# A change to a kernel

A Trainium2 kernel in raw Bass. Each change is traced through the code before it is run; then its result is given, and at the end why.

## The inputs

The reference program's inputs, by name, type and shape:

~~~text
L0_attn_x: float32 [2, 1024, 128]
L0_attn_q_w: float32 [128, 128]
L0_attn_q_b: float32 [128]
L0_attn_k_w: float32 [128, 128]
L0_attn_k_b: float32 [128]
L0_attn_v_w: float32 [128, 128]
L0_attn_v_b: float32 [128]
L0_attn_out_w: float32 [128, 128]
L0_attn_out_b: float32 [128]
L0_attn_proj: float32 [32, 8]
L0_attn_gamma: float32 [128]
L0_attn_beta: float32 [128]
L0_ffn_norm_w: float32 [128]
L0_ffn_wq: float32 [128, 2048]
L0_ffn_keys: float32 [8, 32, 2, 128]
L0_ffn_expert_down: float32 [1024, 128]
L0_ffn_expert_up: float32 [1024, 128]
L1_attn_Wq: float32 [128, 128]
L1_attn_Wk: float32 [128, 128]
L1_attn_Wv: float32 [128, 128]
L1_attn_Wo: float32 [128, 128]
L1_ffn_gate_w: float32 [15, 128]
L1_ffn_fc1_w: float32 [15, 256, 128]
L1_ffn_fc1_b: float32 [15, 256]
L1_ffn_geglu_mult: float32 [15, 128]
L1_ffn_fc2_w: float32 [15, 128, 128]
L1_ffn_fc2_b: float32 [15, 128]
L1_ffn_s_fc1_w: float32 [512, 128]
L1_ffn_s_fc1_b: float32 [512]
L1_ffn_s_geglu_mult: float32 [256]
L1_ffn_s_fc2_w: float32 [128, 256]
L1_ffn_s_fc2_b: float32 [128]
L2_attn_Wq: float32 [2, 128, 128]
L2_attn_Wk: float32 [128, 128]
L2_attn_Wv: float32 [128, 128]
L2_attn_Wo: float32 [128, 256]
L2_ffn_router_weight: float32 [32, 128]
L2_ffn_e_score_bias: float32 [32]
L2_ffn_gate_up_proj: float32 [32, 128, 128]
L2_ffn_down_proj: float32 [32, 128, 64]
L2_ffn_shared_gate_w: float32 [128, 128]
L2_ffn_shared_up_w: float32 [128, 128]
L2_ffn_shared_down_w: float32 [128, 128]
L3_attn_Wq: float32 [128, 1024]
L3_attn_Wk: float32 [128, 1024]
L3_attn_Wv: float32 [128, 1024]
L3_attn_Wg: float32 [128, 1024]
L3_attn_Wa: float32 [128, 16]
L3_attn_ba: float32 [16]
L3_attn_Wo: float32 [1024, 128]
L3_attn_gn_w: float32 [1024]
L3_attn_gn_b: float32 [1024]
L3_ffn_w_gate: float32 [352, 128]
L3_ffn_w_up: float32 [352, 128]
L3_ffn_w_down: float32 [128, 352]
~~~

## The kernel

This version passes the check below. Parts that the changes do not touch are left out, as marked.

~~~python
from contextlib import ExitStack
from itertools import zip_longest
import numpy as np
import concourse.bass as bass
from concourse import mybir
FP32 = mybir.dt.float32
FP32R = mybir.dt.float32r
BF16 = mybir.dt.bfloat16
I32 = mybir.dt.int32
ALU = mybir.AluOpType
ACT = mybir.ActivationFunctionType
AX = mybir.AxisListType
P = 128
B = 2
T = 1024
NT = B * T // P
CT = T // P
GT = 4
# ... lines 19 to 48 left out
""")
COUNTERS = """
# ... lines 51 to 57 stand in the diff
    stored
"""
class Signal:
    def __init__(self, sem):
        self.sem = sem
        self.base = 1
    def at(self, n):
        return self.base + n
    def passed(self, n):
        self.base += n
class Core:
    def __init__(self, nc, ctx):
# ... lines 70 to 83 left out
        self.measured = False
        self.ident = self.keep("ident", [P, P])
# ... lines 86 to 89 left out
        self.comb_dram = nc.dram_tensor("comb_dram", (PART, B * T), FP32, kind="Internal").ap()
        self.banks = ctx.enter_context(nc.psum_tensor("bank", [P, 8, 512], FP32))
        self.bank = [self.banks[:, i, :] for i in range(8)]
    def keep(self, name, shape, dt=FP32):
        return self.ctx.enter_context(self.nc.sbuf_tensor(name, shape, dt))
    def scratch(self, ctx, name, shape, dt=FP32):
        self.names += 1
# ... lines 97 to 121 stand in the diff
                if i % 2 and c is not x_in:
                    act.sem_inc(c.sem, 1)
        @block.vector
        def _(dve):
            for i, c in enumerate(k.counters[names[0]] for names in k.signals):
                if i % 2 == 0 and c is not x_in:
                    dve.sem_inc(c.sem, 1)
        @block.gpsimd
        def _(pool):
            nc.gpsimd.memset(k.ones[:], 1.0)
            nc.gpsimd.drain()
            nc.gpsimd.affine_select(k.ident[:], k.ones[:], pattern=[[1, P]], base=0, channel_multiplier=-1,
# ... lines 134 to 139 stand in the diff
        nc.vector.bn_stats(k.stats[:, t, :], k.x[:, t, :])
    nc.vector.drain()
    for t in tiles:
        nc.vector.bn_aggr(k.mv[:, t, :], k.stats[:, t, :])
    nc.vector.drain()
# ... lines 145 to 148 left out
        self.k, self.rms_eps, self.measured = k, rms_eps, k.measured
        k.measured = False
# ... lines 151 to 212 left out
    def passed(self, turn=True, act=NG, dve=NT - NG):
        self.var_ready.passed(self.roots)
        self.std_ready.passed(self.roots)
        self.affine.passed(1)
        self.xn_ready.passed(dve)
        self.xn_ready_act.passed(act)
        self.transposed.passed(NG * turn)
        self.copied.passed(NG * turn)
# ... lines 221 to 224 left out
        block = ctx.enter_context(nc.Block())
        @block.sync
        def _(sp):
            if load is not None:
                load(sp)
        @block.vector
        def _(dve):
            n.vector(dve)
        @block.tensor
        def _(pe):
            if turn:
                n.tensor(pe)
        @block.scalar
        def _(act):
            n.scales(act)
            for g in range(NG if turn else 0):
                n.copy_turned(act, g)
    n.passed(turn)
PK_H, PK_K, PK_TOP = 8, 32, 16
# ... lines 244 to 255 left out
class ProductKeys:
    def __init__(self, k, ctx, x_dram, wqT, keysT, downT, up, norm_w):
        nc = k.nc
        self.simw = k.scratch(ctx, "pk_simw", [P, 2 * PK_H * PK_K])
        self.down = k.scratch(ctx, "pk_down", [P, PK_E])
# ... lines 261 to 314 stand in the diff
    nc = k.nc
# ... lines 316 to 319 left out
    (sim, sim_out, sim_high, sim_low, sim_t, sim_t_out, best_ready, second, cand_ready, sums, sums_out, masked,
     paired, combined, added_out, hidden, gelu, weighted, product, product_out, rest_found,
     least_ready, added, below, last_paired, last_added, last_weighted) = [k.counter(n) for n in names]
# ... lines 323 to 328 left out
        n_ = pk.normed if scaled_before else Norm(k, ctx, RMS_EPS)
# ... lines 330 to 345 left out
        block = ctx.enter_context(nc.Block())
        @block.sync
        def _(sp):
            if load is not None:
                load(sp)
# ... lines 351 to 726 left out
    k.measured = True
# ... lines 728 to 741 left out
PART = P // 2
# ... lines 743 to 757 left out
class ExpertInputs:
# ... lines 759 to 765 left out
        self.loaded = k.counter("loaded_" + m.tag)
# ... lines 767 to 769 left out
    def load(self, sp):
# ... lines 771 to 784 left out
        for sig in self.units_in:
# ... lines 786 to 795 left out
def experts_ffn(k, ew, load_next=None):
# ... lines 797 to 809 left out
     rounded, hidden, down, down_out, turned, added, stored) = [k.counter(n) for n in names]
# ... lines 811 to 823 left out
    with ExitStack() as ctx:
# ... lines 825 to 836 left out
        block = ctx.enter_context(nc.Block())
# ... lines 838 to 846 left out
        def _(sp):
            def store_comb(g):
                sp.wait_ge(comb_out.sem, comb_out.at(g + 1))
                sp.dma_start(k.comb_dram[0:C, group_of(g)], comb_rows[0:C, g % 2, :]).then_inc(stored.sem, 16)
            def spread_comb(i):
                g, u = divmod(i, U)
                if u == 0:
                    sp.wait_ge(stored.sem, stored.at(16 * (g + 1)))
                if i >= COMB_SLOTS:
                    sp.wait_ge(weighted.sem, weighted.at(i - COMB_SLOTS + 1))
                for h in range(m.halves):
                    rows = slice(h * P // m.halves, (h + 1) * P // m.halves)
                    c = u * m.halves + h
                    sp.dma_start(comb[rows, i % COMB_SLOTS, :], k.comb_dram[c:c + 1, group_of(g)]
                                 .to_broadcast([P // m.halves, 512])).then_inc(comb_in[i % COMB_SLOTS].sem, 16)
            store_comb(0)
            for i in range(ALL):
                if i in STORE:
                    store_comb(STORE[i])
                spread_comb(i)
                if i == U // 2 and load_next is not None:
                    load_next(sp)
        @block.gpsimd
        def _(pool):
            def leave_low(u):
                pool.wait_ge(w_high.sem, w_high.at(u + 1))
                nc.gpsimd.tensor_tensor(low[:, u, :], raw[:, u, 0:3 * P], high[:, u, :].bitcast(FP32),
                                        ALU.subtract).then_inc(w_low_pool.sem, 1)
            def split_hidden(i):
                pool.wait_ge(rounded.sem, rounded.at(i + 1))
                nc.gpsimd.tensor_tensor(hid_low[:, i % HB, :], hid[:, i % HB, :], hid_high[:, i % HB, :].bitcast(FP32),
                                        ALU.subtract).then_inc(hidden.sem, 1)
            pool.wait_ge(copied.sem, copied.at(1))
            nc.gpsimd.memset(tok[:], 0.0).then_inc(cleared.sem, 1)
            EARLY = POOL_UNITS // 2
            if new:
                for u in range(EARLY):
                    leave_low(u)
            for i in range(ALL):
                if new and EARLY + i < POOL_UNITS:
                    leave_low(EARLY + i)
                split_hidden(i)
# ... lines 889 to 1206 left out
    for sig in (var_ready, std_ready, affine, cleared):
        sig.passed(1)
    for sig in (logits, shifted, exped):
        sig.passed(2)
    for sig in (xn_ready_act, transposed, copied, x_rounded, x_low_ready, comb_ready, comb_t, comb_out, down_out, turned,
                added):
        sig.passed(NG)
    stored.passed(16 * NG)
    for slot, sig in enumerate(comb_in):
# ... lines 1216 to 1220 left out
    for sig in (gate_done, up_done, gated, product, weighted, rounded, hidden, down):
        sig.passed(ALL)
    k.measured = True
FV_H, FV_D, FV_M = 16, 8, 32
FV_G = P // FV_M
FV_GR = FV_H // FV_G
FV_V = P // FV_G
FV_LN_EPS = 1e-6
def favor_attention(k, a):
# ... lines 1230 to 1237 left out
    H, D, M, G, V, NGR = FV_H, FV_D, FV_M, FV_G, FV_V, FV_GR
    SLOTS = 3
    with ExitStack() as ctx:
        n_ = Norm(k, ctx)
# ... lines 1242 to 1246 left out
        log_scale, own = s("log_scale", [P, 1]), s("own", [P, G])
# ... lines 1248 to 1258 left out
        rows = ((vb, "fv_vb"), (ob, "fv_ob"), (gamma, "fv_gamma"), (beta, "fv_beta"))
        n_loads, n_rows = 16 * len(loads), 16 * len(rows)
        rows_loaded = k.counter("rows_loaded")
        block = ctx.enter_context(nc.Block())
        bank = k.bank
# ... lines 1264 to 1270 left out
        part = lambda h: slice(h * M, (h + 1) * M)
        LAST = CT - 1
        turned = lambda n: n - n // CT
        ENDS = (4, 8, 12, 14, 16)
        BEGINS = (0,) + ENDS[:-1]
        POOLED = len(ENDS) - 1
        @block.sync
        def _(sp):
            for to, name in loads:
                sp.dma_start(to[:], a[name]).then_inc(loaded.sem, 16)
            for to, name in rows:
                sp.dma_start(to[:], a[name].to_broadcast([P, P])).then_inc(rows_loaded.sem, 16)
        @block.gpsimd
        def _(pool):
# ... lines 1285 to 1293 left out
            def finish(i):
                tiles = slice(BEGINS[i], ENDS[i])
# ... lines 1296 to 1607 left out
    k.measured = True
# ... lines 1609 to 1613 left out
    for sig in (var_ready, std_ready, rstd_ready):
        sig.passed(len(ENDS))
    final.passed(POOLED)
    for sig in (v_ps, v_out):
        sig.passed(NG)
    for sig in (proj, squared, maps, features):
        sig.passed(2 * NG)
    for sig in (scores, masked, sums, sums_out, sums_tok, attn, attn_t, attn_t_out, out, res, val_set):
        sig.passed(NT)
    for sig in (k_tok, k_tok_out, state_ps, state_new):
        sig.passed(NT - B)
PO_H, PO_D = 16, 8
PO_EPS = 1e-6
def position_attention(k, a):
# ... lines 1628 to 1630 left out
    loaded, x_t, x_t_out, qkv, qkv_out, prod_ready, weights, weighted, attn_t, attn_t_out, out, added = [
        k.counter(n) for n in names]
    H, D = PO_H, PO_D
# ... lines 1634 to 1636 left out
        n_ = Norm(k, ctx)
# ... lines 1638 to 1643 left out
        block = ctx.enter_context(nc.Block())
        bank = k.bank
# ... lines 1646 to 1652 left out
        def _(sp):
            sp.dma_start(w[:], a["po_w"]).then_inc(loaded.sem, 16)
            sp.dma_start(wo[:], a["po_wo"]).then_inc(loaded.sem, 16)
            sp.dma_start(angle[:], a["po_angle"]).then_inc(loaded.sem, 16)
        @block.gpsimd
        def _(pool):
            def multiply(c):
                pool.wait_ge(qkv_out.sem, qkv_out.at(c + 1))
                if c >= 2:
                    pool.wait_ge(weights.sem, weights.at(c - 1))
                q, key = qk[:, c % QK, :, 0:P], qk[:, c % QK, :, P:2 * P]
                nc.gpsimd.tensor_tensor(prod[:, c % 2], q.unsqueeze(2).to_broadcast([P, B, B, P]),
                                        key.unsqueeze(1).to_broadcast([P, B, B, P]), ALU.mult).then_inc(prod_ready.sem, 1)
            def weigh(c):
                pool.wait_ge(weights.sem, weights.at(c + 1))
                if c >= 2:
                    pool.wait_ge(attn_t.sem, attn_t.at(c - 1))
                nc.gpsimd.tensor_tensor(weighted_v[:, c % 2].rearrange("p a j (h d) -> p a (j h) d", d=D),
                                        sim[:, c % 2].rearrange("p a j h -> p a (j h)").unsqueeze(3)
                                        .to_broadcast([P, B, B * H, D]),
                                        v[:, c % QK].rearrange("p j (h d) -> p (j h) d", d=D).unsqueeze(1)
                                        .to_broadcast([P, B, B * H, D]), ALU.mult).then_inc(weighted.sem, 1)
            for c in range(CT + 1):
                if c < CT:
                    multiply(c)
                if c >= 1:
                    weigh(c - 1)
# ... lines 1680 to 1725 left out
        def _(act):
            def read_x(c):
                act.wait_ge(x_t.sem, x_t.at(c + 1))
                nc.scalar.copy(xT(c), x_ps(c)).then_inc(x_t_out.sem, 1)
            def read(c):
                act.wait_ge(qkv.sem, qkv.at(c + 1))
                if c >= QK:
                    act.wait_ge(weighted.sem, weighted.at(c - QK + 1))
                nc.scalar.activation(qk[:, c % QK], qkv_ps(c)[:, :, 0:2 * P], ACT.Relu)
                nc.scalar.copy(v[:, c % QK], qkv_ps(c)[:, :, 2 * P:3 * P]).then_inc(qkv_out.sem, 1)
            def read_turned(c):
                act.wait_ge(attn_t.sem, attn_t.at(c + 1))
                if c >= 2:
                    act.wait_ge(out.sem, out.at(c - 1))
                nc.scalar.copy(at_T[:, c % 2].rearrange("p b d -> p (b d)"), attn_ps).then_inc(attn_t_out.sem, 1)
            n_.roots_of(act)
            read_x(0)
            read_x(1)
            for c in range(CT + 2):
                if c < CT:
                    read(c)
                if c >= 2:
                    read_turned(c - 2)
                if c + 2 < CT:
                    read_x(c + 2)
# ... lines 1751 to 1790 left out
    n_.passed(turn=False, act=0, dve=NT)
    loaded.passed(48)
    for sig in (x_t, x_t_out, qkv, qkv_out, prod_ready, weights, weighted, attn_t, attn_t_out, out, added):
        sig.passed(CT)
    k.measured = True
RO_H = 2
ROPE_BASE = 10000.0
def rope_attention(k, a, f4):
# ... lines 1799 to 1805 left out
    H, R = RO_H, RO_H + 1
    SCALE = float(P) ** -0.5
    with ExitStack() as ctx:
# ... lines 1809 to 1814 left out
        rot, part = s("rot", [P, R, T]), s("part", [P, 2, 512])
# ... lines 1816 to 1821 left out
        def load(sp):
# ... lines 1823 to 1829 left out
        norm(k, load=load)
        block = ctx.enter_context(nc.Block())
        bank = k.bank
# ... lines 1833 to 1836 left out
        def _(pool):
            f4.clear(pool)
            nc.gpsimd.drain()
            nc.gpsimd.memset(zeros[:], 0.0)
            nc.gpsimd.tensor_copy(ident16[:], k.ident[:])
            nc.gpsimd.drain()
            nc.gpsimd.affine_select(mask16[:], zeros[:], pattern=[[-1, P]], base=0, channel_multiplier=1,
                                    compare_op=ALU.is_ge, fill=-BIG).then_inc(set_up.sem, 1)
            with pool.Fori(0, B) as b:
                pool.wait_ge(v_ps.sem, v_ps.at(b))
                nc.gpsimd.tensor_copy(xb[:], k.xnT[:, bass.ts(b, T)]).then_inc(x_in.sem, 1)
            f4.round(pool)
# ... lines 1849 to 1969 left out
        def _(dve):
            f4.find_scales(dve)
            dve.wait_ge(first_in.sem, first_in.at(32))
            with dve.Fori(0, B) as b:
                n = 0
                for half in range(2):
                    if half == 1:
                        dve.wait_ge(rest_in.sem, rest_in.at(64))
                    cols = slice(half * 512, (half + 1) * 512)
# ... lines 1979 to 2040 left out
    for sig in (x_in, v_ps, v_out):
        sig.passed(B)
    for sig in (proj, turned):
        sig.passed(B * 2 * R)
    for sig in (scores, maxed, exped, probs_t, low_out, summed, normed):
        sig.passed(B * U)
    high_out.passed(B * HIGH)
    for sig in (out_t, out_t_out, out, added):
# ... lines 2049 to 2110 left out
class Fp4Weights:
    def __init__(self, k, ctx, a):
        nc = k.nc
        self.up = k.scratch(ctx, "f4_up", [P, 2, F4_I])
        self.down = k.scratch(ctx, "f4_down", [P, 3, P])
        self.rows = k.scratch(ctx, "f4_rows", [P, 2, 3, P])
        self.cols = k.scratch(ctx, "f4_cols", [P, F4_I])
        self.k, self.dram, self.loaded = k, a, k.counter("f4_loaded")
    def load(self, sp):
# ... lines 2120 to 2128 left out
    def find_scales(self, dve):
        nc, loaded, cleared, scaled = self.k.nc, self.loaded, self.k.counter("f4_cleared"), self.k.counter("f4_scaled")
# ... lines 2131 to 2143 left out
    def round(self, pool):
        nc, scaled, rounded = self.k.nc, self.k.counter("f4_scaled"), self.k.counter("f4_rounded")
# ... lines 2146 to 2170 left out
        for c, (at, n) in enumerate(F4_CHUNKS):
# ... lines 2172 to 2178 left out
        for c, (at, n) in enumerate(F4_CHUNKS):
            nc.scalar.copy(self.down[0:n, c, :], k.bank[2][0:n, c * P:(c + 1) * P])
    def passed(self):
        self.loaded.passed(16 * 7)
        for name, n in (("f4_cleared", 1), ("f4_scaled", 2), ("f4_rounded", 2), ("f4_turned", 1)):
            self.k.counter(name).passed(n)
def fp4_ffn(k, f4, out_dram=None):
    nc, last, stored = k.nc, out_dram is not None, k.counter("stored")
# ... lines 2187 to 2189 left out
        k.counter(n) for n in names]
    S = 2
# ... lines 2192 to 2195 left out
    with ExitStack() as ctx:
        s = lambda name, shape: k.scratch(ctx, "f4_" + name, shape)
        n_ = Norm(k, ctx)
# ... lines 2199 to 2203 left out
        block = ctx.enter_context(nc.Block())
        bank = k.bank
# ... lines 2206 to 2208 left out
        def _(sp):
            if last:
                for i in range(NS):
                    tiles = slice(i * S, (i + 1) * S)
                    sp.wait_ge(added.sem, added.at(i + 1))
                    sp.dma_start(out_dram.rearrange("b (c p) d -> p (b c) d", p=P)[:, tiles, :],
                                 k.x[:, tiles, :]).then_inc(stored.sem, 16)
                sp.wait_ge(stored.sem, stored.at(16 * NS))
# ... lines 2217 to 2391 left out
    k.measured = not last
    n_.passed(turn=False, act=NT - ON_DVE, dve=0)
    for sig in (x_up, x_rounded, x_t, x_copied, x_peaked):
# ... lines 2395 to 2397 left out
    for sig in (h_up, h_t, out, added, h_peaked):
        sig.passed(NS)
    for sig in (products, gated, hidden, h_t_out):
        sig.passed(S * NS)
DE_H, DE_D = 16, 64
DE_PAIRS = DE_H // 2
# ... lines 2404 to 2416 left out
def decay_heads(k, a, x_parts, values, stats):
    nc = k.nc
    D, NP, H = DE_D, DE_PAIRS, DE_H
    NU = NP * NG
# ... lines 2421 to 2423 left out
    (loaded, x_high, x_low, wv_high_ready, wv_low_ready, tables, logits, absolute, soft, alpha_ready, cum, diff, decays,
     cols_ready, rows_ps, rows_act, rows_dve, v_ps, v_act, v_dve, rest_ready) = [k.counter(n) for n in names]
# ... lines 2426 to 2428 left out
    (qk_loaded, w_high_ready, w_low_ready, proj, half, qk_ready, query_decay, scaled, k_tok, k_tok_out, v_decayed, scores,
     exponents, exped, weighted, state_ps, states, o_ps_ready, o_out) = [k.counter(n) for n in names]
    names = ("do_loaded", "do_wg_high", "do_wg_low", "do_moments", "do_means", "do_var", "do_std", "do_gates_ps", "do_gates",
             "do_gated", "do_out", "do_added")
# ... lines 2433 to 2439 stand in the diff
        n_ = Norm(k, ctx)
# ... lines 2441 to 2444 left out
        z, az, ln, la = [s(n, [P, NT * H]) for n in ("z", "az", "ln", "la")]
# ... lines 2446 to 2455 stand in the diff
        kT, qs = s("k", [P, 2, 512]), s("qs", [P, 3, 512])
# ... lines 2457 to 2460 left out
        st = s("states", [P, B, CT, P])
        G = NP * B
# ... lines 2463 to 2472 left out
        block = ctx.enter_context(nc.Block())
        bank = k.bank
        query_ps, key_ps, score_ps, o_ps, state_bank = bank[0], bank[1], bank[2:4], bank[6], bank[7]
# ... lines 2476 to 2479 left out
        place = lambda n: (*divmod(n, NG), GROUPS[n % NG])
        @block.sync
        def _(sp):
            sp.dma_start(wa[:], a["de_wa"]).then_inc(loaded.sem, 16)
            sp.dma_start(ba[:], a["de_ba"].to_broadcast([P, H])).then_inc(loaded.sem, 16)
            sp.dma_start(wv[:], a["de_wv"]).then_inc(loaded.sem, 16)
# ... lines 2486 to 2492 stand in the diff
            sp.dma_start(gn_w, a["de_gn_w"]).then_inc(out_loaded.sem, 16)
            sp.dma_start(gn_b, a["de_gn_b"]).then_inc(out_loaded.sem, 16)
            sp.dma_start(mean_w, a["de_mean"]).then_inc(out_loaded.sem, 16)
            def spread_sums(n):
# ... lines 2497 to 2504 stand in the diff
            for n in range(NU):
                spread_sums(n)
        @block.gpsimd
        def _(pool):
            pool.wait_ge(n_.xn_ready.sem, n_.xn_ready.at(NT - NG))
# ... lines 2510 to 2520 stand in the diff
            def split_weights(p):
                pool.wait_ge(w_high_ready.sem, w_high_ready.at(p + 1))
                nc.gpsimd.tensor_tensor(w_low[:, p % 2, :], w[:, p, :], w_high[:, p % 2, :].bitcast(FP32),
                                        ALU.subtract).then_inc(w_low_ready.sem, 1)
            def decay_values(n):
                p, q, g = place(n)
                if n >= 2:
                    pool.wait_ge(state_ps.sem, state_ps.at(n - 1))
                nc.gpsimd.tensor_tensor(
# ... lines 2530 to 2532 left out
                    ALU.mult).then_inc(v_decayed.sem, 1)
# ... lines 2534 to 2545 left out
            nc.gpsimd.tensor_tensor(wv_low[:], wg, wv_high[:].bitcast(FP32), ALU.subtract).then_inc(wg_low_ready.sem, 1)
        @block.tensor
        def _(pe):
# ... lines 2549 to 2559 left out
            def turn_decays():
                pe.wait_ge(cols_ready.sem, cols_ready.at(1))
# ... lines 2562 to 2566 left out
            def project_values(t):
# ... lines 2568 to 2574 left out
                for c in range(2):
# ... lines 2576 to 2581 left out
                    half_w = slice(c * 512, (c + 1) * 512)
                    multiply_parts(nc, value_banks[m % 3][:], [part[:, tokens] for part in x_parts],
                                   (wv_high[:, half_w], wv_low[:, half_w])).then_inc(v_ps.sem, 1)
            def project_query(n):
                p, q, g = place(n)
# ... lines 2587 to 2593 stand in the diff
                p, q, g = place(n)
                if n >= 1:
                    pe.wait_ge(k_tok_out.sem, k_tok_out.at(n))
                multiply_parts(nc, key_ps[:], (w_high[:, p % 2, P:2 * P], w_low[:, p % 2, P:2 * P]),
                               [part[:, g * 512:(g + 1) * 512] for part in x_parts]).then_inc(proj.sem, 1)
            def turn_keys(n):
                pe.wait_ge(qk_ready.sem, qk_ready.at(2 * n + 2))
# ... lines 2601 to 2611 stand in the diff
                for j in range(GT):
                    at = slice(j * P, (j + 1) * P)
                    for h in range(2):
                        own = slice(h * D, (h + 1) * D)
                        ins = nc.tensor.matmul(score_ps[h][:, at], kT[own, n % 2, at], qf[own, n % 2, at], start=True,
                                               stop=True)
                ins.then_inc(scores.sem, 1)
            def state_sums(n):
                pe.wait_ge(k_tok_out.sem, k_tok_out.at(n + 1))
                pe.wait_ge(v_decayed.sem, v_decayed.at(n + 1))
                if n >= 1:
                    pe.wait_ge(states.sem, states.at(n))
# ... lines 2624 to 2628 left out
                ins.then_inc(state_ps.sem, 1)
            def attend(n):
                p, q, g = place(n)
                if n >= 1:
                    pe.wait_ge(o_out.sem, o_out.at(n))
                pe.wait_ge(scaled.sem, scaled.at(n + 1))
                pe.wait_ge(states.sem, states.at(n + 1))
# ... lines 2636 to 2645 left out
                ins.then_inc(o_ps_ready.sem, 1)
            def project_gates(m):
# ... lines 2648 to 2651 left out
                multiply_parts(nc, gates_banks[m % AHEAD][:], (wv_high[:, pairs], wv_low[:, pairs]),
                               [part[:, g * 512:(g + 1) * 512] for part in x_parts]).then_inc(gates_ps.sem, 1)
# ... lines 2654 to 2666 left out
            for t in range(NT):
                project_values(t)
                if t == 4:
                    sum_logs()
                if t == 11:
# ... lines 2672 to 2682 stand in the diff
                if n + 1 < NU:
                    project_query(n + 1)
                    project_key(n + 1)
                score(n)
# ... lines 2687 to 2693 stand in the diff
                    project_gates(0)
                    pe.wait_ge(k_tok_out.sem, k_tok_out.at(NU))
# ... lines 2696 to 2698 left out
            attend(NU - 1)
            pe.wait_ge(weighted.sem, weighted.at(2 * NU))
# ... lines 2701 to 2711 left out
        def _(act):
# ... lines 2713 to 2717 left out
            def round_weights(p):
                if p >= 2:
                    act.wait_ge(proj.sem, proj.at(2 * NG * (p - 1)))
                nc.scalar.copy(w_high[:, p % 2, :], w[:, p, :]).then_inc(w_high_ready.sem, 1)
# ... lines 2722 to 2725 left out
            def read_keys(n):
                act.wait_ge(k_tok.sem, k_tok.at(n + 1))
# ... lines 2728 to 2742 left out
            def read_attention(n):
                p, q, g = place(n)
                act.wait_ge(o_ps_ready.sem, o_ps_ready.at(n + 1))
                nc.scalar.copy(values[:, p, g * 512:(g + 1) * 512], o_ps[:]).then_inc(o_out.sem, 1)
# ... lines 2747 to 2753 left out
            nc.scalar.copy(wv_high[:], wv[:]).then_inc(wv_high_ready.sem, 1)
            for g in range(NG):
                act.wait_ge(n_.transposed.sem, n_.transposed.at(g + 1))
                nc.scalar.copy(x_parts[0][:, g * 512:(g + 1) * 512], bank[g][:]).then_inc(x_high.sem, 1)
# ... lines 2758 to 2766 left out
            nc.scalar.activation(flat(expcum), flat(ncum), ACT.Exp, scale=-1.0).then_inc(decays.sem, 1)
# ... lines 2768 to 2771 left out
            for h in range(2):
                own = slice(h * D, (h + 1) * D)
                ins = nc.scalar.activation(total[own, :, :], totals[own, :, :, h], ACT.Exp)
# ... lines 2775 to 2778 left out
            for m in range(10, 2 * NT, 2):
                read_values(m)
# ... lines 2781 to 2788 stand in the diff
                if n + 1 < NU:
                    tanh_half(n + 1)
                decay_scores(n)
                if n + 1 < NU:
# ... lines 2793 to 2797 left out
                if n == NU - NG:
                    act.wait_ge(out_loaded.sem, out_loaded.at(80))
                    nc.scalar.copy(wv_high[:], wg).then_inc(wg_high_ready.sem, 1)
            act.wait_ge(weighted.sem, weighted.at(2 * NU - 2))
# ... lines 2802 to 2804 left out
            act.wait_ge(weighted.sem, weighted.at(2 * NU))
# ... lines 2806 to 2813 left out
        def _(dve):
# ... lines 2815 to 2820 left out
            def silu(n):
                for i, ps in enumerate((query_ps, key_ps)):
                    dve.wait_ge(half.sem, half.at(2 * n + i + 1))
# ... lines 2824 to 2831 stand in the diff
                dve.wait_ge(exped.sem, exped.at(2 * n + h + 1))
                nc.vector.tensor_tensor(pr[:, n % 2, h, :], score_ps[h][:], ex[:, n % 2, h, :], ALU.mult).then_inc(weighted.sem, 1)
            def step_states(n):
                p, q, g = place(n)
                b = g // 2
                dve.wait_ge(state_ps.sem, state_ps.at(n + 1))
# ... lines 2838 to 2846 left out
                ins.then_inc(states.sem, 1)
            def measure_heads(n):
                p, q, g = place(n)
                dve.wait_ge(o_out.sem, o_out.at(n + 1))
# ... lines 2851 to 2899 left out
            for g in range(NG):
                part = slice(g * 512, (g + 1) * 512)
                dve.wait_ge(x_high.sem, x_high.at(g + 1))
                dve.wait_ge(n_.copied.sem, n_.copied.at(g + 1))
                nc.vector.tensor_tensor(x_parts[1][:, part], bank[g][:], x_parts[0][:, part].bitcast(FP32),
                                        ALU.subtract).then_inc(x_low.sem, 1)
# ... lines 2906 to 2917 left out
            nc.vector.scalar_tensor_tensor(la[:], z[:], -1.0, ln[:], op0=ALU.mult, op1=ALU.subtract).then_inc(alpha_ready.sem, 1)
# ... lines 2919 to 2922 left out
            dve.wait_ge(tables.sem, tables.at(1))
            nc.vector.tensor_copy(cols[:, :, CUM], by_tile(gate_bank[:, 0:NT * H]))
            nc.vector.drain()
            nc.vector.tensor_tensor(flat(rest), gate_bank[:, NT * H:2 * NT * H], flat(ncum), ALU.add).then_inc(diff.sem, 2)
# ... lines 2927 to 2936 stand in the diff
                read_values(m)
# ... lines 2938 to 2945 stand in the diff
                if n + 1 < NU:
# ... lines 2947 to 2950 left out
                if n + 1 < NU:
# ... lines 2952 to 2962 left out
    k.measured = True
# ... lines 2964 to 2967 left out
    for sig in (wg_high_ready, wg_low_ready, moments, means, var_ready, std_ready):
        sig.passed(1)
    added.passed(NG)
    for sig in (gates_ps, gates, gated, out):
        sig.passed(NG * NP)
    for sig in (x_high, x_low, rows_ps):
        sig.passed(NG)
    for sig in (wv_high_ready, wv_low_ready, logits, absolute, soft, alpha_ready, cum, cols_ready, rest_ready):
# ... lines 2976 to 2985 stand in the diff
        sig.passed(NT)
# ... lines 2987 to 2993 stand in the diff
def program(nc, a, out):
# ... lines 2995 to 3019 left out
def lay_out(inputs):
# ... lines 3021 to 3032 left out
    mult = np.concatenate([f["L1_ffn_geglu_mult"], f["L1_ffn_s_geglu_mult"].reshape(2, P)])
# ... lines 3034 to 3041 left out
    up = np.concatenate([gu[:, :, 1].reshape(16, P, P), f["L2_ffn_shared_up_w"][None]])
# ... lines 3043 to 3090 left out
~~~

## The check

Each version is built for the chip and then run in the instruction-level simulator with its race detector on. The run must end, and the outputs must be finite and agree with the reference within bounds. A version can fail by a data race, a semaphore race, a deadlock, NaN or inf, wrong values, a read of memory that it has not written, or a refusal by the build. The simulator fills memory that was never written with NaN and refuses most reads of bytes that still belong to an earlier tile.

## Change 1, to the kernel above

~~~diff
--- before.py
+++ after.py
@@ -51,7 +51,7 @@
     units_in_0 units_in_1 units_in_2 units_in_3 loaded_geglu loaded_swiglu comb_stored
     comb_in_0 comb_in_1 comb_in_2 comb_in_3 comb_in_4
     rows_loaded ro_first_in ro_rest_in loaded set_up f4_loaded f4_cleared f4_scaled f4_rounded f4_turned dh_loaded
-    x_in x_in_1 x_in_2 x_in_3
+    x_in
     norm_var_ready norm_std_ready norm_affine
     xn_ready_act xn_ready xn_transposed
     xnT_copied
@@ -97,25 +97,19 @@
         return ctx.enter_context(self.nc.sbuf_tensor(f"{name}_{self.names}", shape, dt))
     def counter(self, name):
         return self.counters[name]
-    def x_pieces(self):
-        return [self.counter(n) for n in ("x_in", "x_in_1", "x_in_2", "x_in_3")]
-    def keep_busy(self, bank, n):
-        for _ in range(n):
-            self.nc.tensor.matmul(self.bank[bank][:, 0:P], self.ident[:], self.ident[:], start=True, stop=True)
     def load_square_root(self, act):
         self.nc.scalar.activation(self.unused[:], self.ones[:, 0:1], ACT.Sqrt)
-def constants(k, x_dram, load=None):
+def constants(k, x_dram, load=None, build=None):
     nc = k.nc
     x_in = k.counter("x_in")
     x_in.base = 0
     with nc.Block() as block:
         @block.sync
         def _(sp):
-            for g, piece in enumerate(k.x_pieces()):
-                tiles = slice(g * GT, (g + 1) * GT)
-                sp.dma_start(k.x[:, tiles, :], x_dram.rearrange("b (c p) d -> p (b c) d", p=P)[:, tiles, :]).then_inc(piece.sem, 16)
+            sp.dma_start(k.x[:], x_dram.rearrange("b (c p) d -> p (b c) d", p=P)).then_inc(x_in.sem, 16)
             if load is not None:
                 load(sp)
+            sp.wait_ge(x_in.sem, x_in.at(16))
         @block.scalar
         def _(act):
             for i, c in enumerate(k.counters[names[0]] for names in k.signals):
@@ -134,6 +128,10 @@
                                     compare_op=ALU.is_equal, fill=0.0)
             nc.gpsimd.affine_select(k.causal[:], k.ones[:], pattern=[[1, P]], base=0, channel_multiplier=-1,
                                     compare_op=ALU.is_ge, fill=0.0)
+            if build is not None:
+                nc.gpsimd.drain()
+                build()
+    x_in.passed(16)
 def measure(k, tiles):
     nc = k.nc
     for t in tiles:
@@ -261,54 +259,43 @@
         self.up = k.scratch(ctx, "pk_up", [P, PK_E // P, P])
         self.pick = k.scratch(ctx, "pk_pick", [P, PK_K, PK_K], FP32R)
         loaded, folded, scaled = k.counter("loaded"), k.counter("pk_folded"), k.counter("pk_scaled")
-        rest_loaded = k.counter("rows_loaded")
         self.normed = n_ = Norm(k, ctx, RMS_EPS)
         with ExitStack() as inner:
             wq = k.scratch(inner, "pk_wq", [P, 2 * PK_H, P])
             keys = k.scratch(inner, "pk_keys", [P, 2 * PK_H, PK_K])
             nw = k.scratch(inner, "pk_norm_w", [P, 1])
             def load(sp):
-                sp.dma_start(nw[:], norm_w).then_inc(loaded.sem, 16)
                 sp.dma_start(wq[:], wqT.rearrange("(h c) d -> c h d", c=P)).then_inc(loaded.sem, 16)
                 sp.dma_start(keys[:], keysT).then_inc(loaded.sem, 16)
-                sp.dma_start(self.down[:], downT).then_inc(rest_loaded.sem, 16)
-                sp.dma_start(self.up[:], up.rearrange("(c p) d -> p c d", p=P)).then_inc(rest_loaded.sem, 16)
-            constants(k, x_dram, load)
+                sp.dma_start(nw[:], norm_w).then_inc(loaded.sem, 16)
+                sp.dma_start(self.down[:], downT).then_inc(loaded.sem, 16)
+                sp.dma_start(self.up[:], up.rearrange("(c p) d -> p c d", p=P)).then_inc(loaded.sem, 16)
+            def build():
+                for at in range(0, P, PK_K):
+                    rows = slice(at, at + PK_K)
+                    own = k.ident[rows, rows].unsqueeze(1 + (at // PK_K + 1) % 2).to_broadcast([PK_K, PK_K, PK_K])
+                    nc.gpsimd.tensor_tensor(self.pick[rows, :, :], own, own, ALU.mult)
+            constants(k, x_dram, load, build)
             block = inner.enter_context(nc.Block())
             @block.scalar
             def _(act):
                 n_.scales(act)
-            @block.gpsimd
-            def _(pool):
-                for at in range(0, P, PK_K):
-                    rows = slice(at, at + PK_K)
-                    own = k.ident[rows, rows].unsqueeze(1 + (at // PK_K + 1) % 2).to_broadcast([PK_K, PK_K, PK_K])
-                    nc.gpsimd.tensor_tensor(self.pick[rows, :, :], own, own, ALU.mult)
             @block.tensor
             def _(pe):
-                k.keep_busy(1, 24)
-                pe.wait_ge(loaded.sem, loaded.at(48))
+                pe.wait_ge(loaded.sem, loaded.at(80))
                 for h in range(2 * PK_H):
                     ins = nc.tensor.matmul(k.bank[0][:, h * PK_K:(h + 1) * PK_K], wq[:, h, :], keys[:, h, :],
                                            start=True, stop=True)
                 ins.then_inc(folded.sem, 1)
             @block.vector
             def _(dve):
-                for g, piece in enumerate(k.x_pieces()):
-                    dve.wait_ge(piece.sem, piece.at(16))
-                    measure(k, range(g * GT, (g + 1) * GT))
-                n_.measured = True
                 n_.vector(dve)
-                dve.wait_ge(loaded.sem, loaded.at(48))
+                dve.wait_ge(loaded.sem, loaded.at(80))
+                nc.vector.tensor_scalar(self.down[:], self.down[:], nw[:, 0:1], None, ALU.mult)
                 dve.wait_ge(folded.sem, folded.at(1))
                 nc.vector.tensor_scalar(self.simw[:], k.bank[0][:], nw[:, 0:1], None,
                                         ALU.mult).then_inc(scaled.sem, 1)
-                dve.wait_ge(rest_loaded.sem, rest_loaded.at(32))
-                nc.vector.tensor_scalar(self.down[:], self.down[:], nw[:, 0:1], None, ALU.mult)
-        for piece in k.x_pieces():
-            piece.passed(16)
-        rest_loaded.passed(32)
-        loaded.passed(48)
+        loaded.passed(80)
         folded.passed(1)
         scaled.passed(1)
 def product_key_ffn(k, pk, load=None):
@@ -2433,7 +2420,7 @@
     (out_loaded, wg_high_ready, wg_low_ready, moments, means, var_ready, std_ready, gates_ps, gates, gated, out,
      added) = [k.counter(n) for n in names]
     GROUPS = (0, 2, 1, 3)
-    CUM, _, DEC_HIGH, DEC_LOW = [slice(i * H, (i + 1) * H) for i in range(4)]
+    CUM, DEC = slice(0, H), slice(H, 2 * H)
     SPREAD = 3
     stored, spread = k.counter("comb_stored"), [k.counter(n) for n in COMB_IN[:SPREAD]]
     with ExitStack() as ctx:
@@ -2446,10 +2433,9 @@
         ncum, rest, expcum = [s(n, [P, NT, H]) for n in ("ncum", "rest", "expcum")]
         total = s("total", [P, NT, NP])
         cols = s("cols", [P, NT, P])
-        rows = s("rows", [P, NT * P], FP32R)
-        pick_queries = s("pick_queries", [P, H, D], FP32R)
         cum_of = s("cum_of", [P, SPREAD, 2, 512])
-        cum_rows = cum_of[0:H].rearrange("p a h n -> p (a h n)")[:, 0:NT * P]
+        decay_of = s("decay_of", [P, SPREAD, 512])
+        sum_rows = cum_of[0:2 * H].rearrange("p a h n -> p (a h n)")[:, 0:NT * P]
         w = s("w", [P, NP, 2 * P])
         w_high, w_low = s("w_high", [P, 2, 2 * P], FP32R), s("w_low", [P, 2, 2 * P], FP32R)
         th, qf = s("th", [P, 2, 512]), s("qf", [P, 2, 512])
@@ -2486,7 +2472,7 @@
             sp.dma_start(w[:], a["de_w"]).then_inc(qk_loaded.sem, 16)
             sp.wait_ge(rows_act.sem, rows_act.at(2))
             sp.wait_ge(rows_dve.sem, rows_dve.at(2))
-            sp.dma_start(k.comb_dram[0:H, :], cum_rows).then_inc(stored.sem, 16)
+            sp.dma_start(k.comb_dram[0:2 * H, :], sum_rows).then_inc(stored.sem, 16)
             sp.wait_ge(rows_ps.sem, rows_ps.at(NG))
             sp.dma_start(wg, a["de_wg"]).then_inc(out_loaded.sem, 16)
             sp.dma_start(wo, a["de_wo"].rearrange("(c p) d -> p c d", p=P)).then_inc(out_loaded.sem, 16)
@@ -2497,8 +2483,12 @@
                 p, q, g = place(n)
                 if n >= SPREAD:
                     sp.wait_ge(exped.sem, exped.at(2 * (n - SPREAD + 1)))
+                    sp.wait_ge(scaled.sem, scaled.at(n - SPREAD + 1))
                 for h in range(2):
                     head = 2 * p + h
+                    sp.dma_start(decay_of[h * D:(h + 1) * D, n % SPREAD, :],
+                                 k.comb_dram[H + head:H + head + 1, g * 512:(g + 1) * 512]
+                                 .to_broadcast([D, 512])).then_inc(spread[n % SPREAD].sem, 16)
                     sp.dma_start(cum_of[:, n % SPREAD, h, :], k.comb_dram[head:head + 1, g * 512:(g + 1) * 512]
                                  .to_broadcast([P, 512])).then_inc(spread[n % SPREAD].sem, 16)
             sp.wait_ge(stored.sem, stored.at(16))
@@ -2510,11 +2500,8 @@
             nc.gpsimd.memset(cols[:], 0.0).then_inc(tables.sem, 1)
             pool.wait_ge(wv_high_ready.sem, wv_high_ready.at(1))
             nc.gpsimd.tensor_tensor(wv_low[:], wv[:], wv_high[:].bitcast(FP32), ALU.subtract).then_inc(wv_low_ready.sem, 1)
-            column = lambda part, n: k.ident[:, part].unsqueeze(2).to_broadcast([P, H, n])
-            nc.gpsimd.tensor_tensor(pick_queries[:], column(DEC_HIGH, D), column(DEC_LOW, D),
-                                    ALU.add).then_inc(tables.sem, 1)
             def mask_sums(n):
-                pool.wait_ge(spread[n % SPREAD].sem, spread[n % SPREAD].at(32 * (n // SPREAD + 1)))
+                pool.wait_ge(spread[n % SPREAD].sem, spread[n % SPREAD].at(64 * (n // SPREAD + 1)))
                 both = cum_of[:, n % SPREAD].rearrange("p h (g n) -> p (h g) n", n=P)
                 nc.gpsimd.affine_select(both, both, pattern=[[0, 2 * GT], [1, P]], base=0, channel_multiplier=-1,
                                         compare_op=ALU.is_ge, fill=-BIG).then_inc(exponents.sem, 1)
@@ -2587,7 +2574,7 @@
                 if q == 0:
                     pe.wait_ge(w_low_ready.sem, w_low_ready.at(p + 1))
                 if n >= 1:
-                    pe.wait_ge(scaled.sem, scaled.at(n))
+                    pe.wait_ge(qk_ready.sem, qk_ready.at(2 * n - 1))
                 multiply_parts(nc, query_ps[:], (w_high[:, p % 2, 0:P], w_low[:, p % 2, 0:P]),
                                [part[:, g * 512:(g + 1) * 512] for part in x_parts]).then_inc(proj.sem, 1)
             def project_key(n):
@@ -2601,11 +2588,6 @@
                 for j in range(GT):
                     ins = nc.tensor.transpose(key_ps[:, j * P:(j + 1) * P], kT[:, n % 2, j * P:(j + 1) * P], k.ident[:])
                 ins.then_inc(k_tok.sem, 1)
-            def spread_query_decay(n):
-                p, q, g = place(n)
-                pe.wait_ge(qk_ready.sem, qk_ready.at(2 * n + 1))
-                nc.tensor.matmul(query_ps[:], pick_queries[:, 2 * p:2 * p + 2, :].rearrange("p h d -> p (h d)"),
-                                 rows[:, g * 512:(g + 1) * 512], start=True, stop=True).then_inc(query_decay.sem, 1)
             def score(n):
                 if n >= 1:
                     pe.wait_ge(weighted.sem, weighted.at(2 * n))
@@ -2672,11 +2654,10 @@
                     turn_decays()
             pe.wait_ge(rows_act.sem, rows_act.at(2))
             pe.wait_ge(rows_dve.sem, rows_dve.at(2))
-            pe.wait_ge(tables.sem, tables.at(3))
+            pe.wait_ge(tables.sem, tables.at(2))
             project_query(0)
             project_key(0)
             turn_keys(0)
-            spread_query_decay(0)
             pe.wait_ge(v_act.sem, v_act.at(NT))
             pe.wait_ge(v_dve.sem, v_dve.at(NT))
             for n in range(NU):
@@ -2687,7 +2668,6 @@
                 state_sums(n)
                 if n + 1 < NU:
                     turn_keys(n + 1)
-                    spread_query_decay(n + 1)
                 if n + 1 == NU:
                     pe.wait_ge(wg_low_ready.sem, wg_low_ready.at(1))
                     pe.wait_ge(scaled.sem, scaled.at(NU))
@@ -2781,8 +2761,7 @@
                 if m in (24, 26):
                     i = (m - 24) // 2
                     act.wait_ge(rows_ps.sem, rows_ps.at(i + 1))
-                    nc.scalar.copy(cum_rows[:, i * 512:(i + 1) * 512], bank[i][0:H, :])
-                    nc.scalar.copy(rows[:, i * 512:(i + 1) * 512], bank[i][:]).then_inc(rows_act.sem, 1)
+                    nc.scalar.copy(sum_rows[:, i * 512:(i + 1) * 512], bank[i][0:2 * H, :]).then_inc(rows_act.sem, 1)
             tanh_half(0)
             read_keys(0)
             for n in range(NU):
@@ -2824,8 +2803,10 @@
                     nc.vector.scalar_tensor_tensor((qf, kT)[i][:, n % 2, :], th[:, i, :], 1.0, ps[:], op0=ALU.add,
                                                    op1=ALU.mult).then_inc(qk_ready.sem, 1)
             def scale_queries(n):
-                dve.wait_ge(query_decay.sem, query_decay.at(n + 1))
-                nc.vector.tensor_tensor(qs[:, n % 3, :], qf[:, n % 2, :], query_ps[:], ALU.mult).then_inc(scaled.sem, 1)
+                nc.vector.drain()
+                dve.wait_ge(spread[n % SPREAD].sem, spread[n % SPREAD].at(64 * (n // SPREAD + 1)))
+                nc.vector.tensor_tensor(qs[:, n % 3, :], qf[:, n % 2, :], decay_of[:, n % SPREAD, :],
+                                        ALU.mult).then_inc(scaled.sem, 1)
             def weigh(n, h):
                 if h == 0:
                     dve.wait_ge(scores.sem, scores.at(n + 1))
@@ -2927,10 +2908,7 @@
             read_values(9)
             read_values(11)
             dve.wait_ge(decays.sem, decays.at(1))
-            nc.vector.tensor_copy(cols[:, :, DEC_HIGH].bitcast(FP32R), expcum[:])
-            nc.vector.drain()
-            nc.vector.tensor_tensor(cols[:, :, DEC_LOW].bitcast(FP32R), expcum[:], cols[:, :, DEC_HIGH],
-                                    ALU.subtract).then_inc(cols_ready.sem, 1)
+            nc.vector.tensor_copy(cols[:, :, DEC], expcum[:]).then_inc(cols_ready.sem, 1)
             dve.wait_ge(decays.sem, decays.at(2))
             nc.vector.memset(state_bank[:], 0.0).then_inc(tables.sem, 1)
             for m in range(13, 2 * NT, 2):
@@ -2938,8 +2916,7 @@
                 if m in (25, 27):
                     i = 2 + (m - 25) // 2
                     dve.wait_ge(rows_ps.sem, rows_ps.at(i + 1))
-                    nc.vector.tensor_copy(cum_rows[:, i * 512:(i + 1) * 512], bank[i][0:H, :])
-                    nc.vector.tensor_copy(rows[:, i * 512:(i + 1) * 512], bank[i][:]).then_inc(rows_dve.sem, 1)
+                    nc.vector.tensor_copy(sum_rows[:, i * 512:(i + 1) * 512], bank[i][0:2 * H, :]).then_inc(rows_dve.sem, 1)
             silu(0)
             scale_queries(0)
             for n in range(NU):
@@ -2976,10 +2953,10 @@
         sig.passed(1)
     for sig in (decays, rows_act, rows_dve):
         sig.passed(2)
-    tables.passed(3)
+    tables.passed(2)
     stored.passed(16)
     for i, sig in enumerate(spread):
-        sig.passed(32 * len(range(i, NU, SPREAD)))
+        sig.passed(64 * len(range(i, NU, SPREAD)))
     diff.passed(3)
     v_ps.passed(2 * NT)
     for sig in (v_act, v_dve):
@@ -2987,7 +2964,7 @@
     for sig in (w_high_ready, w_low_ready):
         sig.passed(NP)
     exponents.passed(NU)
-    for sig in (query_decay, scaled, k_tok, k_tok_out, v_decayed, scores, state_ps, states, o_ps_ready, o_out):
+    for sig in (scaled, k_tok, k_tok_out, v_decayed, scores, state_ps, states, o_ps_ready, o_out):
         sig.passed(NU)
     for sig in (proj, half, qk_ready, exped, weighted):
         sig.passed(2 * NU)
~~~

### Trace

1. Hunks in order.
 - COUNTERS: `x_in_1..3` go.
 - `x_pieces` and `keep_busy` go. `constants` gains `build`, one x load, an SP wait on `x_in`, and `x_in.passed(16)`.
 - ProductKeys: five loads on `loaded` (80), `pick` built inside `constants`, no PE warmup, `down` scaled before `simw`.
 - decay_heads names: `DEC` is columns 16:32 of `cols`. `rows` and `pick_queries` go, `decay_of` [P,3,512] arrives, `sum_rows` has 32 partitions.
 - SP: stores 32 rows to `comb_dram`, spreads four DMAs per unit, adds a wait on `scaled`.
 - Pool: no `pick_queries`, `mask_sums` waits for 64.
 - PE: `project_query` waits on `qk_ready`, `spread_query_decay` goes, `tables` count is 2.
 - ACT and DVE: one row copy per bank; `scale_queries` reads `decay_of`; a single DEC copy.
 - `passed` counts follow.

2. x load. `x_in.base = 0`, and both set-up loops skip `x_in`. The DMA adds 16 and SP waits for `x_in.at(16)` = 16, all in the first Block. Then `x_in.passed(16)` makes the base 16, the sum that piece 0 left before. The x data is in before SP leaves the Block. The DVE work on x is in the next Block, behind this one.

3. Who measures x now? The explicit `measure` loop and `n_.measured = True` go, so `Norm` keeps `k.measured`, which Core sets to False. `n_.vector` lies in omitted lines. The flag exists so that an unmeasured norm measures for itself, but that branch cannot be read here. No printed line contradicts it.

4. `build`. Pool order is memset, drain, affine_select of ident, affine_select of causal, drain, then four tensor_tensors reading `k.ident[rows, rows]` and writing `pick[rows]`. Could a Q7 core read ident rows from another core? Each instruction reads and writes the same 32 partitions, so each core stays on its own, and the drain stands between. `pick` is allocated before `constants` runs.

5. `loaded`. Its base is 1 from the set-up increment; five DMAs give 81; PE and DVE wait for `loaded.at(80)` = 81. Only the full sum meets it, which agrees with the Trainium skill's DMA page: several DMAs in flight together on one semaphore are safe only at the total. `down` and `nw` are both in by then. `simw` reads bank 0 after `folded`. The PE warmup wrote bank 1, which nothing here reads. `passed(80)` matches.

6. `sum_rows`. `cum_of[0:32]` flattened has 3*2*512 = 3072 columns, cut to 2048, so slots 0 and 1 are covered. ACT writes columns 0..1023 from banks 0 and 1, DVE 1024..2047 from banks 2 and 3, both at partitions 0:32. SP waits for both counts of 2, stores into `comb_dram[0:32]` of 64 rows, and waits `stored.at(16)` before spreading. That wait closes overwriting `cum_of` while the store still reads it.

7. Contents. `cols[:, :, CUM]` is copied after the wait on `tables`, followed by a drain. `cols[:, :, DEC]` is copied after `decays.at(1)` and carries `cols_ready`. After the transpose, partition 16+head of the bank holds expcum for that head. For unit (p, g), SP reads row `H + head`, head = 2p+h, into partitions h*64..h*64+63. The removed matmul chose the same heads: `pick_queries[:, 2*p:2*p+2, :]` flattened as (h d). The values agree, with no high/low split needed.

8. `spread` counts. Unit n adds four times 16 = 64 to slot n%3. Unit 0 waits for base+64, unit 3 for base+128, unit 31 (slot 1, n//3 = 10) for base+704. Slot lengths are 11, 11, 10, and `passed` gives 704, 704, 640. Can unit 3's increments help to meet unit 0's wait? SP waits `exped.at(2)`, which follows Pool's `mask_sums(0)` wait, and `scaled.at(1)`, which follows DVE's wait. Both waiters are past before unit 3 is issued. The same two waits release `cum_of` and `decay_of` slots, so no overwrite race remains there.

9. Deadlock. DVE `scale_queries(0)` needs unit 0's spread, which needs the store, which needs `rows_act` 2 and `rows_dve` 2; DVE issued its row copies earlier in its queue. For unit n+1, SP asks for `scaled.at(n-1)` and `exped.at(2*(n-1))`, that is unit n-2. DVE and ACT finish those without unit n+1. No cycle appears.

10. Query bank. `project_query(n)` overwrites bank 0 after `qk_ready.at(2n-1)`. silu adds two per unit, query first, so for n=1 the count 1 means query 0 was read; for n=31 the count 61 is query 30. silu waits on `half`, so ACT's tanh read is over as well. `scale_queries` no longer reads bank 0, so no bank conflict comes from it.

11. The old wait also implied that key n-1 was read, which protected `th[:, 1]`. `project_key(n)` still waits `k_tok_out.at(n)`, and `turn_keys(n-1)` behind it waited `qk_ready.at(2n)`. The key half of `th` is thus released before the key projection that feeds the next tanh. That closes it, provided the omitted tanh lines wait on `proj` for the half they write.

12. `qs` slot reuse. The old wait on `query_decay` placed `scale_queries(n+1)` late in PE order. Now it follows silu(n+1), hence `half`, hence `proj` of unit n+1, at the head of PE iteration n. Slot (n+1)%3 was last read by attend(n-2). Only attend(NU-1) stands after the loop, so iteration n-1 issues attend(n-2), ahead of that projection. The Trainium skill's TensorE page states that matmuls start and complete in program order, so three slots suffice; the loop line itself is omitted.

13. `qf`. `scale_queries` reads it after silu on DVE. The Trainium skill's VectorE page warns that its own pipeline flush does not make such a read safe; here an explicit `nc.vector.drain()` stands between, besides the wait. silu(n+1) rewrites the slot score(n-1) read; that score precedes project_query(n+1) on PE. score(n) itself reads `qf` after `turn_keys(n)` waited `qk_ready.at(2n+2)`, so the wait lost with `spread_query_decay` is covered.

14. `tables`. Increments left are Pool's memset of `cols` and DVE's memset of `state_bank`: 2. PE waits for 2, DVE for 1 before issuing its own, and `passed(2)` agrees. `query_decay` gets no increments and is dropped from `passed`.

15. Space and operands. `rows` (8 KiB) and `pick_queries` (4 KiB) go, `decay_of` adds 6 KiB, so it shrinks. The new multiply has two SBUF inputs both starting at partition 0; the row copies read PSUM on ACT and DVE, which is legal.

16. Weighing. The riskiest new accesses are the reuse of `decay_of` slots, closed by `sp.wait_ge(scaled.sem, scaled.at(n - SPREAD + 1))`, and of `qs`, closed by PE order through `proj`. Among what stays unread are the unmeasured branch of `Norm` and any omitted use of removed helpers. No fault follows from the printed lines, so the forecast is a pass.

Verdict before the run: it passes the check (chance of passing: 89 in 100).

### Result

The version passed the check.

## Why change 1 passed

A near version failed with a data race:

~~~text
RaceCondition: Single-core race (core 0)
READ(dh_qf_282) without proper synchronization with prior op WRITE(dh_qf_282) which is DVE instruction #3458, but this READ is only synchronized with DVE instructions through #3455.
[cut]
~~~

From that version to this one (the hunks that bear on the fault; 7 others are left out):

~~~diff
--- before.py
+++ after.py
@@ -2817,4 +2804,5 @@
                                                    op1=ALU.mult).then_inc(qk_ready.sem, 1)
             def scale_queries(n):
+                nc.vector.drain()
                 dve.wait_ge(spread[n % SPREAD].sem, spread[n % SPREAD].at(64 * (n // SPREAD + 1)))
                 nc.vector.tensor_tensor(qs[:, n % 3, :], qf[:, n % 2, :], decay_of[:, n % SPREAD, :],
~~~

The easiest place to break was `scale_queries`. `silu(n)` writes `qf[:, n % 2, :]` on DVE, and `scale_queries(n)` then reads it on the same engine.

In the passing kernel that read stood behind `dve.wait_ge(query_decay.sem, query_decay.at(n + 1))`. PE raised `query_decay` only after `pe.wait_ge(qk_ready.sem, qk_ready.at(2 * n + 1))`, so the wait covered the `qf` write through PE. The change removes `query_decay`. The new wait, on `spread[n % SPREAD]`, counts DMAs that fill `decay_of` and `cum_of`, and these do not depend on this unit's `qf`. For unit 0 only `nc.vector.drain()` now orders the pair.

The near version lacks that drain. Its message names a read of `dh_qf_282` after DVE write #3458, synchronized only through #3455. The reader and the unit are not named. The printed readers of `qf` are `scale_queries` and `score(n)`; `score(n)` follows PE's wait `qk_ready.at(2 * n + 2)` in `turn_keys(n)`, and the repair, a drain on DVE in front of the read in `scale_queries`, points to `scale_queries`.

The deciding rule is from the Trainium skill's VectorE page: the automatic flush does not make a same-engine read-after-write safe. Its PSUM page says an explicit drain waits for the engine to go idle. The near version on a chip: not run. The 7 other hunks between the two versions are not printed; the shift from line 2817 to 2804 agrees with the 13 lines that change 1 removes in `Core`, `constants` and `ProductKeys`, where nothing touches `qf`.

The trace in hindsight. Step 13 decided it: it found the `qf` read behind `silu` and named the explicit drain, which is the line the near version lacks.

Step 4 is false in "so each core stays on its own": cores count from the operand's start partition, so for rows from 32 core 0 handles partitions 32 to 47, which core 2 wrote in the start-0 `affine_select`. The `nc.gpsimd.drain()` before `build()` closes it alone.

Steps 3, 8, 9, 11 and 12 rest partly on left-out lines: the unmeasured branch of `Norm`, the `exped` and loop order, the tanh waits, the place of `attend`. The pass settles these for the simulator only.

To carry over. When a cross-engine wait is replaced by one on a DMA, check whether the old wait also ordered a same-engine write and read on VectorE; if so, an explicit drain or semaphore must take its place.
